# A change to a kernel

A Trainium2 kernel in raw Bass. Each change is traced through the code before it is run; then its result is given, and at the end why.

## The inputs

The reference program's inputs, by name, type and shape:

~~~text
L0_attn_x: float32 [1, 8192, 512]
L0_attn_wq: float32 [512, 512]
L0_attn_bq: float32 [512]
L0_attn_wk: float32 [512, 512]
L0_attn_bk: float32 [512]
L0_attn_wv: float32 [512, 512]
L0_attn_bv: float32 [512]
L0_attn_wbeta: float32 [512, 16]
L0_attn_bbeta: float32 [16]
L0_attn_wo: float32 [512, 512]
L0_attn_bo: float32 [512]
L0_attn_w1: float32 [512, 2048]
L0_attn_b1: float32 [2048]
L0_attn_w2: float32 [2048, 512]
L0_attn_b2: float32 [512]
L0_attn_ln1_scale: float32 [512]
L0_attn_ln2_scale: float32 [512]
L0_ffn_Win: float32 [512, 64]
L0_ffn_bin_: float32 [64]
L0_ffn_W1: float32 [64, 16]
L0_ffn_b1: float32 [64, 16]
L0_ffn_W2: float32 [64, 16]
L0_ffn_b2: float32 [64]
L0_ffn_Wout: float32 [64, 512]
L0_ffn_bout: float32 [512]
~~~

## The kernel

This version passes the check below. Parts that the changes do not touch are left out, as marked.

~~~python
import itertools
from contextlib import ExitStack
import concourse.bass as bass
import concourse.mybir as mybir
import numpy as np
F32 = mybir.dt.float32
F32R = mybir.dt.float32r
ALU = mybir.AluOpType
ACT = mybir.ActivationFunctionType
AX = mybir.AxisListType
P = 128
D = 512
NF = D // P
HEADS, HD = 16, 32
GROUPS = HEADS // 4
DFF = 2048
NM = DFF // P
TOK = 512
NB = TOK // P
SUP = 1024
CH = 32
NC = SUP // CH
NU = GROUPS * NC
TC = TOK // CH
TU = GROUPS * TC
P1, V1, K1, Q1, KT1 = range(5)
B2, P2, V2, K2, Q2 = range(5)
WIDE = 3 * CH
LN_EPS, RMS_EPS, NORM_EPS = 1e-5, 1e-6, 1e-6
SHORT = {"allow_slow_non_contiguous": True}
C_ID, C_GM, C_BD, C_EYE, C_POW, C_END = 0, 128, 192, 196, 228, 244
# ... lines 32 to 45 left out
    def __init__(self, sem):
        self.sem, self.count, self.work, self.waited = sem, 0, [], {}
    def do(self, issue, *waits):
        self.wait(*waits)
        self.count += 1
        self.work.append(("do", issue, None))
        return self.sem, self.count
    def wait(self, *waits):
        for w in waits:
            if w is None:
                continue
            if isinstance(w, list):
                self.wait(*w)
                continue
            sem, value = w
            if self.waited.get(id(sem), 0) < value:
                self.waited[id(sem)] = value
                self.work.append(("wait", sem, value))
    def dma(self, box, out, src, *waits, **kw):
        self.wait(*waits)
        box.count += 16
        self.work.append(("dma", (out, src, kw), box.sem))
        return box.sem, box.count
    def run(self, eng):
        for kind, what, arg in self.work:
            if kind == "wait":
                eng.wait_ge(what, arg)
            elif kind == "do":
                what(eng).then_inc(self.sem, 1)
            else:
                out, src, kw = what
                eng.dma_start(out, src, **kw).then_inc(arg, 16)
class Box:
    def __init__(self, sem):
        self.sem, self.count = sem, 0
def macaron(nc, a, consts, out, x1_d, z_d, heads_d, beta_d, lt_d):
    T = a["L0_attn_x"].shape[1]
    NT, NS = T // TOK, T // SUP
# ... lines 84 to 88 left out
    with top:
        def sem(name):
            return top.enter_context(nc.semaphore(name))
        def box(name):
            return Box(sem(name))
        pe, act, dve, pool, sp = (Lane(sem(f"s_{n}")) for n in ("pe", "act", "dve", "pool", "sp"))
        lanes = (pe, act, dve, pool, sp)
        def sbuf(stack, name, shape, dt=F32):
            return stack.enter_context(nc.sbuf_tensor(name, shape, dt))
        bank = [top.enter_context(nc.psum_tensor(f"bank{i}", [P, 512], F32)) for i in range(8)]
# ... lines 99 to 138 left out
            def ag(e):
                for b in range(NB):
                    r = e.bn_aggr(mv[:, b, :], stats[:, b, :])
                return r
# ... lines 143 to 148 left out
        def apply_norm(dst, src, rs, nm, got, freed):
            return [act.do(lambda e, b=b: e.activation(dst[:, b, :], src[:, b, :], ACT.Identity,
                                                       bias=nm[:, b:b + 1], scale=rs[:, b:b + 1]),
                           got, freed) for b in range(NB)]
        def apply_norm_block(dst, src, rs, nm, b, got, freed):
            return act.do(lambda e: e.activation(dst[:, b, :], src[:, b, :], ACT.Identity, bias=nm[:, b:b + 1],
                                                 scale=rs[:, b:b + 1]), got, freed)
        def turn(src, f, bk, got):
            def go(e):
                for b in range(NB):
                    r = e.transpose(bank[bk][:, b * P:(b + 1) * P], src[:, b, f * P:(f + 1) * P], ident)
                return r
            return pe.do(go, got, par, bank_read[bk])
        def hidden(xT, got, bk, relu, g, g_free, R, key, pace=2):
            def mm(e):
                for f in range(NF):
                    r = e.matmul(bank[bk][:, :], win[:, f, :], xT[:, f, :], start=f == 0, stop=f == NF - 1)
                return r
# ... lines 167 to 184 left out
        def ffn_out(g, got, buf, base, banks):
            done = []
            for b in range(NB):
                bk = banks[b % len(banks)]
                m = pe.do(lambda e, b=b, bk=bk: e.matmul(bank[bk][:, :], g[:, b * P:(b + 1) * P], wout[:, :],
                                                         start=True, stop=True), got, bank_read[bk])
                t = dve.do(lambda e, b=b, bk=bk: e.tensor_tensor(buf[:, b, :], bank[bk][:, :], buf[:, b, :],
                                                                 ALU.add), m, base)
                bank_read[bk] = t
                done.append(t)
            return done, m
        def add_row(buf, rowt, got):
            return [pool.do(lambda e, b=b: e.tensor_tensor(buf[:, b, :], buf[:, b, :], rowt[:, :], ALU.add),
                            got) for b in range(NB)]
        def load_split(pieces, stage, d_stage):
            ends = []
            free = [None] * len(stage)
            for i, (src, hi, lo) in enumerate(pieces):
                j = i % len(stage)
                s = stage[j]
                t = sp.dma(d_stage[j], s, src, free[j])
                th = act.do(lambda e, s=s, hi=hi: e.activation(hi, s, ACT.Copy), t)
                tl = dve.do(lambda e, s=s, hi=hi, lo=lo: e.tensor_tensor(lo, s, hi, ALU.subtract), th)
                free[j] = tl
                ends.append([th, tl])
            return ends
        def product(e, o, lhs, rhs, first, last):
            e.matmul(o, lhs[0], rhs[0], start=first, stop=False)
            e.matmul(o, lhs[0], rhs[1], start=False, stop=False)
            return e.matmul(o, lhs[1], rhs[0], start=False, stop=last)
        def flat(v):
            return v.rearrange("p u j -> p (u j)")
        def bd_build(lane, dst, src, n, *waits):
            return lane.do(lambda e: e.tensor_tensor(
                dst, src.unsqueeze(2).broadcast_to([P, n, 4, CH]),
                bdmask.unsqueeze(1).unsqueeze(3).broadcast_to([P, n, 4, CH]), ALU.mult), *waits)
        def bd_build_act(lane, dst, src, n, *waits):
            def go(e):
                for h in range(4):
                    r = e.activation(dst[:, :, h, :], src, ACT.Copy, scale=bdmask[:, h:h + 1])
                return r
            return lane.do(go, *waits)
        def barrier():
            now = [(ln.sem, ln.count) for ln in (pe, act, dve, pool) if ln.count]
            for ln in lanes:
                ln.wait(now)
        kinds = ("v", "q", "k")
        def projections():
            with ExitStack() as st:
# ... lines 234 to 276 left out
                X = [sbuf(st, f"X{i}", [P, NB, D]) for i in range(2)]
                Y = [sbuf(st, f"Y{i}", [P, NB, D]) for i in range(2)]
# ... lines 279 to 296 left out
                def front(t):
                    i = t % 2
                    got = sp.dma(d_x[i], X[i][:, :, :], x_v[t], x1_stored[i])
                    yield
                    tn = yield from layernorm(X[i], stats[0], mv[0], rs[0], nm[0], got, T1.get(("xn", t - 1)))
                    xn, xb = [], []
                    for b in range(NB):
                        xn += [apply_norm_block(Y[i], X[i], rs[0], nm[0], b, tn, T1.get(("hturn", t - 2)))]
                        xb += [dve.do(lambda e, b=b: e.tensor_tensor(X[i][:, b, :], X[i][:, b, :], boutb[:, :],
                                                                     ALU.add), xn[-1], half_b)]
                        T1["xn", t], T1["xb", t] = xn, xb
                        yield
                turn_banks = itertools.cycle((3, 4, 5))
                def turn_x(t, f):
                    i, bk = t % 2, next(turn_banks)
                    T1["xturn", t] = m = turn(Y[i], f, bk, T1["xn", t])
                    T1["xT", t] = bank_read[bk] = act.do(
                        lambda e: e.activation(xT[:, f, :], bank[bk][:, :], ACT.Copy), m, T1.get(("win", t - 1)))
                def s2(t):
                    return hidden(xT, T1["xT", t], next(turn_banks), relu, g[t % 2], T1.get(("wout", t - 2)), T1, t)
# ... lines 317 to 338 left out
                def turn_h(t, f):
                    hi, lo = hT
                    bk, free = next(turn_banks), T1.get(("proj", t - 1))
                    T1["hturn", t] = m = turn(Y[t % 2], f, bk, T1["h", t])
                    th = act.do(lambda e: e.activation(hi[:, f, :], bank[bk][:, :], ACT.Copy,
                                                       scale=ln1[:, f:f + 1]), m, free, tw)
                    T1["hT", t, f] = bank_read[bk] = dve.do(lambda e: e.scalar_tensor_tensor(
                        lo[:, f, :], bank[bk][:, :], ln1[:, f:f + 1], hi[:, f, :], ALU.mult, ALU.subtract),
                        m, th, free)
                def units(g4):
                    return slice(g4 * TC, (g4 + 1) * TC)
# ... lines 350 to 386 left out
                def store(t, kind, slot, g4, got):
                    u = units(g4)
                    stored[kind, g4] = sp.dma(d_hb[kind, g4], heads_d[t, :, slot, u, :], hb[:, slot, u, :], got)
                def prepare(t, g4):
                    u = units(g4)
                    K = hb[:, K1, u, :]
# ... lines 393 to 416 left out
                def spread(t, g4):
                    finish(prep[t, g4])
                    for u in range(g4 * TC, (g4 + 1) * TC, 4):
                        spread_four(t, u)
                def spread_four(t, u):
                    k = (u // 4) % 4
                    build, lane = (bd_build, pool) if k % 2 else (bd_build_act, act)
                    T1["bd", t, u // TC] = T1["bdk", k] = build(
                        lane, bdk[k][:, :, :, :], rawk[:, u:u + 4, :], 4, T1["kbT", t, u // TC],
                        T1.get(("bdu", k)))
                def gram(t, u):
                    k, g4 = (u // 4) % 4, u // TC
                    bk = 6 + k % 2
                    def mm(e):
                        for n in range(4):
                            r = e.matmul(bank[bk][:, n * WIDE:(n + 1) * WIDE].rearrange("p (s i) -> p s i", s=3),
                                         bdk[k][:, n, :, :].rearrange("p h j -> p (h j)"),
                                         hb[:, K1:KT1 + 1, u + n, :], start=True, stop=True)
                        return r
                    m = pe.do(mm, T1["bdk", k], T1["kT", t, g4], T1["q", t, g4], bank_read[bk])
                    T1["bdu", k] = m
                    gb = bank[bk][:, 0:4 * WIDE].rearrange("p (u s i) -> p u s i", s=3, i=CH)
                    t1 = dve.do(lambda e: e.tensor_tensor(
                        ltb[:, u:u + 4, :], gb[:, :, 2, :], gmask[:, 0:1, :].broadcast_to([P, 4, CH]), ALU.mult),
                        m, stored.get(("lt", g4)))
                    t2 = dve.do(lambda e: e.tensor_tensor(
                        hb[:, P1, u:u + 4, :], gb[:, :, 1, :], gmask[:, 1:2, :].broadcast_to([P, 4, CH]),
                        ALU.mult), m, stored.get(("p", g4)))
                    bank_read[bk] = [t1, t2]
                    T1["gram", t, g4] = m
# ... lines 447 to 450 left out
                def finish(*chains):
                    for c in chains:
                        for _ in c:
                            pass
# ... lines 455 to 464 left out
                def tick():
                    for c in list(chains):
                        if next(c, 0) == 0:
                            chains.remove(c)
                def project(t, kind, g4=0):
                    product_of(t, kind, g4)
                    if kind == "k":
                        prep[t, g4] = prepare(t, g4)
                        chains.append(prep[t, g4])
                    tick()
                def grams(t, u, n):
                    for m in range(n):
                        gram(t, u + 4 * m)
                for t in range(NT):
# ... lines 479 to 491 left out
                    for g4 in range(1, GROUPS):
                        if t:
                            grams(t - 1, g4 * TC, 2)
                        project(t, "v", g4)
                        if g4 == 1 and t + 1 < NT:
                            chains.append(x1_chain)
                        if t:
# ... lines 499 to 508 left out
                    for what, n in (("h", 0), ("h", 1), ("x", 0), ("g", 0), ("h", 2), ("g", 1), ("x", 1), ("h", 3),
                                    ("g", 2), ("x", 2), ("g", 3), ("x", 3)):
                        if what == "g":
                            gram(t, 4 * n)
                        elif what == "h" and t + 1 < NT:
                            turn_h(t + 1, n)
                        elif what == "x" and t + 2 < NT:
                            turn_x(t + 2, n)
                for g4 in range(1, GROUPS):
                    spread(NT - 1, g4)
                    grams(NT - 1, g4 * TC, 4)
                return [list(stored.values()), x1_stored]
        stored1 = projections()
        barrier()
        for ln in lanes:
            ln.wait(stored1)
        def delta():
            with ExitStack() as st:
                wo = sbuf(st, "wo_hi", [P, NF, D], F32R), sbuf(st, "wo_lo", [P, NF, D], F32R)
                bo = sbuf(st, "bo", [P, D])
                hd = [sbuf(st, f"hd{i}", [P, 5, TU, CH]) for i in range(2)]
                bg = [sbuf(st, f"bg2{i}", [P, TC, GROUPS]) for i in range(2)]
                lt = [sbuf(st, f"lt{i}", [P, NU, CH]) for i in range(2)]
                sysb = sbuf(st, "sysb", [P, CH, 4, CH])
                tmp = sbuf(st, "tmp", [P, 4 * 16 * 15])
                bdn = [sbuf(st, f"bdn{i}", [P, 4, 4, CH]) for i in range(2)]
                bdu = [sbuf(st, f"bdu{i}", [P, 4, 4, CH]) for i in range(2)]
                bdr = [sbuf(st, f"bdr{i}", [P, 4, 4, CH]) for i in range(2)]
                ur = [sbuf(st, f"ur{i}", [P, 4, 2, HD]) for i in range(2)]
                op = [sbuf(st, f"op{i}", [P, 4, 2, HD]) for i in range(3)]
                gt = [sbuf(st, f"gt{i}", [P, 4, CH]) for i in range(3)]
                psi = [sbuf(st, f"psi{i}", [P, 4, HD]) for i in range(3)]
                fi = [sbuf(st, f"fi{i}", [P, 4, HD]) for i in range(3)]
                sT = [sbuf(st, f"sT{i}", [P, 4, HD]) for i in range(2)]
                oT = [sbuf(st, f"oT{i}", [P, GROUPS, P]) for i in range(2)]
                oh = [(sbuf(st, f"oT_hi{i}", [P, GROUPS, P], F32R), sbuf(st, f"oT_lo{i}", [P, GROUPS, P], F32R))
                      for i in range(2)]
                x1b = [sbuf(st, f"x1b{i}", [P, D]) for i in range(2)]
                zb = [sbuf(st, f"zb{i}", [P, D]) for i in range(2)]
                stat2 = [sbuf(st, f"stat2{i}", [P, 6]) for i in range(2)]
                mv2 = [sbuf(st, f"mv2{i}", [P, 2]) for i in range(2)]
                rs2 = [sbuf(st, f"rs2{i}", [P, 1]) for i in range(2)]
                nm2 = [sbuf(st, f"nm2{i}", [P, 1]) for i in range(2)]
# ... lines 552 to 556 left out
                E = {}
                def load_tile(t):
                    i = t % 2
                    free = E.get(("tile", t - 2))
                    sp.dma(d_hd[i], hd[i][:, P2:Q2 + 1, :, :], heads_d[t], free)
                    got = sp.dma(d_hd[i], bg[i][:, :, :], beta_d[t], E.get(("hd", t - 2)))
                    E["hd", t] = [got]
                    yield
                    for g4 in range(GROUPS):
                        u = slice(g4 * TC, (g4 + 1) * TC)
                        E["hd", t] = [got, pool.do(lambda e, g4=g4, u=u: e.tensor_tensor(
                            hd[i][:, B2, u, :], hd[i][:, K2, u, :],
                            bg[i][:, :, g4:g4 + 1].broadcast_to([P, TC, HD]), ALU.mult), got, free)]
                        yield
                def solver(s):
                    L = lt[s % 2]
                    got = sp.dma(d_ltl[s % 2], L[:, :, :].rearrange("p (g c) i -> p g c i", g=GROUPS), lt_d[s],
                                 E.get(("lt", s - 2)))
                    yield DMA_WEIGHT
                    for i4 in range(0, CH, 4):
                        bk = 2 + (i4 // 4) % 2
                        def go(e, i4=i4, bk=bk):
                            for n in range(4):
                                r = e.transpose(bank[bk][:, n * P:(n + 1) * P], L[:, :, i4 + n], ident)
                            return r
                        m = pe.do(go, got, bank_read[bk])
                        ev = act.do(lambda e, i4=i4, bk=bk: e.activation(
                            sysb[:, i4:i4 + 4, :, :].rearrange("p i h j -> p (i h j)"), bank[bk][:, :], ACT.Copy),
                            m, E.get("back"))
                        bank_read[bk] = ev
                        yield TURN_WEIGHT
                    t = ev
                    N = sysb[:, :, :, :].rearrange("p i h j -> p h i j")
                    for j in range(1, CH - 1):
                        rows = CH - 1 - j
                        tt = tmp[:, 0:4 * rows * j].rearrange("p (h i k) -> p h i k", h=4, i=rows)
                        t = dve.do(lambda e, j=j, rows=rows, tt=tt: e.tensor_tensor(
                            tt, N[:, :, j + 1:CH, j:j + 1].broadcast_to([P, 4, rows, j]),
                            N[:, :, j:j + 1, 0:j].broadcast_to([P, 4, rows, j]), ALU.mult), t)
                        yield 4 * rows * j + 64
                        t = dve.do(lambda e, j=j, tt=tt: e.tensor_tensor(
                            N[:, :, j + 1:CH, 0:j], N[:, :, j + 1:CH, 0:j], tt, ALU.add), t)
                        yield 4 * rows * j + 64
                    for i4 in range(0, CH, 4):
                        bk = 2 + (i4 // 4) % 2
                        def back(e, i4=i4, bk=bk):
                            for n in range(4):
                                r = e.transpose(bank[bk][:, n * P:(n + 1) * P],
                                                sysb[:, i4 + n, :, :].rearrange("p h j -> p (h j)"), ident)
                            return r
                        m = pe.do(back, t, bank_read[bk])
                        ev = act.do(lambda e, i4=i4, bk=bk: e.activation(
                            L[:, :, i4:i4 + 4].rearrange("p u i -> p i u"),
                            bank[bk][:, :].rearrange("p (i u) -> p i u", i=4), ACT.Copy), m)
                        bank_read[bk] = ev
                        yield TURN_WEIGHT
                    E["back"] = m
                    E["nt", s] = ev
                DMA_WEIGHT, TURN_WEIGHT = 8192, 700
                total = DMA_WEIGHT + 2 * (CH // 4) * TURN_WEIGHT + 2 * sum(4 * (CH - 1 - j) * j + 64
                                                                           for j in range(1, CH - 1))
                share = total / (NC - 2)
                def advance(chain, weight):
                    while weight > 0:
                        weight -= next(chain, weight)
                    return weight
                def unit(b, c, n):
                    return b.rearrange("p (g c) j -> p g c j", g=GROUPS)[:, :, c % n, :]
                def lhs(b):
                    return b.rearrange("p h j -> p (h j)")
                UR, OUT_U, OUT_R = 4, 5, 1
                def wide(bk, n):
                    return bank[bk][:, n * WIDE:(n + 1) * WIDE].rearrange("p (s j) -> p s j", s=3)
                def narrow(bk):
                    return bank[bk][:, 0:4 * WIDE].rearrange("p (g s j) -> p g s j", g=4, s=3)
                def spread(c):
                    s, k = c // NC, c % 2
                    E["lt", s] = E["n", k] = bd_build_act(act, bdn[k][:, :, :, :], unit(lt[s % 2][:, :, :], c, NC),
                                                          4, E["nt", s], E.get(("bdn", k)))
                def products(c):
                    k, h = c % 2, hd[(c // TC) % 2]
                    def mm(e):
                        for n in range(4):
                            r = e.matmul(wide(UR, n), lhs(bdn[k][:, n, :, :]), h[:, V2:Q2 + 1, n * TC + c % TC, :],
                                         start=True, stop=True)
                        return r
                    m = pe.do(mm, E["n", k], bank_read[UR], E["hd", c // TC])
                    E["bdn", k] = m
                    t = dve.do(lambda e: e.tensor_tensor(
                        ur[k][:, :, :, :], narrow(UR)[:, :, 0:2, :],
                        h[:, V2:K2 + 1, :, :].rearrange("p s (g c) j -> p g s c j", g=GROUPS)[:, :, :, c % TC, :],
                        ALU.add), m, E.get(("bd", k)))
                    bank_read[UR] = t
                    r = bd_build(pool, bdr[k][:, :, :, :], ur[k][:, :, 1, :], 4, t, E.get(("out_r", k)))
                    u = bd_build(pool, bdu[k][:, :, :, :], ur[k][:, :, 0, :], 4, t, E.get(("out_u", k)))
                    E["bd", k] = [r, u]
                    E["bdr", k], E["bdu", k] = r, u
                def within_pe(c):
                    k, h = c % 2, hd[(c // TC) % 2]
                    def mm(bd, bk, made):
                        def go(e):
                            for n in range(4):
                                r = e.matmul(wide(bk, n), lhs(bd[k][:, n, :, :]), h[:, B2:V2 + 1, n * TC + c % TC, :],
                                             start=True, stop=True)
                            return r
                        return pe.do(go, made, E["hd", c // TC], bank_read[bk])
                    E["out_r", k] = mm(bdr, OUT_R, E["bdr", k])
                    E["out_u", k] = mm(bdu, OUT_U, E["bdu", k])
                def within_rest(c):
                    k, r, h = c % 2, c % 3, hd[(c // TC) % 2]
                    pu, pr = narrow(OUT_U), narrow(OUT_R)
                    tf = dve.do(lambda e: e.tensor_tensor(
                        fi[r][:, :, :], eye.unsqueeze(1).broadcast_to([P, 4, HD]), pr[:, :, B2, :],
                        ALU.subtract), E["out_r", k], E.get(("step", r)))
                    tg = dve.do(lambda e: e.tensor_tensor(gt[r][:, :, :], unit(h[:, Q2, :, :], c, TC),
                                                          pr[:, :, P2, :], ALU.subtract),
                                E["out_r", k], E.get(("sg", r)))
                    bank_read[OUT_R] = [tg, tf]
                    to = act.do(lambda e: e.activation(op[r][:, :, :, :], pu[:, :, B2:P2 + 1, :], ACT.Copy),
                                E["out_u", k], E.get(("o", r)), E.get(("psi", r)))
                    bank_read[OUT_U] = to
                    E["op", r], E["gt", r], E["fi", r] = to, tg, tf
                    E["tile", c // TC] = [E["out_u", k], tg]
                def turn_psi(c):
                    r = c % 3
                    E["psi", r] = dve.do(lambda e: e.transpose(psi[r][:, :, :], op[r][:, :, B2, :]), E["op", r],
                                         E.get(("st", r)))
                def tiles(e, bk, lhsT, rhs):
                    for n in range(4):
                        for h in range(4):
                            r = slice(32 * h, 32 * h + 32)
                            i = e.matmul(bank[bk][r, n * 32:(n + 1) * 32], lhsT[r, n, :], rhs[r, n, :],
                                         start=True, stop=True)
                    return i
                def step(c):
                    k, r = c % 2, c % 3
                    m = pe.do(lambda e: tiles(e, 6, fi[r], sT[k]), E["fi", r], E["state"], bank_read[6])
                    E["step", r] = m
                    E["state"] = E["st", r] = bank_read[6] = dve.do(lambda e: e.tensor_tensor(
                        sT[1 - k][:, :, :], bank[6][:, 0:P].rearrange("p (g d) -> p g d", g=4),
                        psi[r][:, :, :], ALU.add), m, E["psi", r], E.get(("sread", 1 - k)))
                def across_pe(c):
                    k, r = c % 2, c % 3
                    E["sg", r] = E["sread", k] = pe.do(lambda e: tiles(e, 7, sT[k], gt[r]), E["gt", r], bank_read[7])
                def across_rest(c):
                    r, o2 = c % 3, (c // 4) % 2
                    E["o", r] = E["oT", o2] = bank_read[7] = dve.do(lambda e: e.tensor_tensor(
                        oT[o2][:, :, (c % 4) * CH:(c % 4 + 1) * CH],
                        bank[7][:, 0:P].rearrange("p (g d) -> p g d", g=4),
                        op[r][:, :, P2, :], ALU.add), E["sg", r], E["op", r],
                        E.get(("oTr", o2)) if c % 4 == 0 else None)
                def residual(blk):
                    o2 = blk % 2
                    tx = sp.dma(d_x1b[o2], x1b[o2][:, :], x1_d[blk * P:(blk + 1) * P, :], E.get(("y", o2)))
                    yield
                    q = dve.do(lambda e: e.bn_stats(stat2[o2][:, :], x1b[o2][:, :]), tx)
                    q = dve.do(lambda e: e.bn_aggr(mv2[o2][:, :], stat2[o2][:, :]), q, E.get(("y", o2)))
                    q = pool.do(lambda e: e.tensor_scalar(rs2[o2][:, :], mv2[o2][:, 1:2], LN_EPS, None,
                                                          ALU.add), q, E.get(("y", o2)))
                    q = pool.do(lambda e: e.tensor_tensor(rs2[o2][:, :], rs2[o2][:, :], neg_half[:, 0:1],
                                                          ALU.pow), q)
                    yield
                    q = dve.do(lambda e: e.scalar_tensor_tensor(
                        nm2[o2][:, :], mv2[o2][:, 0:1], -1.0, rs2[o2][:, :], ALU.mult, ALU.mult), q)
                    y = act.do(lambda e: e.activation(zb[o2][:, :], x1b[o2][:, :], ACT.Identity,
                                                      bias=nm2[o2][:, 0:1], scale=rs2[o2][:, 0:1]),
                               q, E.get(("z", o2)))
                    E["y", o2] = y
                    yield
                    E["yb", o2] = pool.do(lambda e: e.tensor_tensor(zb[o2][:, :], zb[o2][:, :], bo[:, :],
                                                                    ALU.add), y, two)
                    yield
                def split_out(blk):
                    o2 = blk % 2
                    th = act.do(lambda e: e.activation(oh[o2][0][:, :, :], oT[o2][:, :, :], ACT.Copy),
                                E["oT", o2], E.get(("wo", o2)))
                    E["oh", o2] = E["oTr", o2] = pool.do(lambda e: e.tensor_tensor(
                        oh[o2][1][:, :, :], oT[o2][:, :, :], oh[o2][0][:, :, :], ALU.subtract), th,
                        E.get(("wo", o2)))
                def out_product(blk, f):
                    o2 = blk % 2
                    m = pe.do(lambda e: product(e, bank[0][:, :], (oh[o2][0][:, f, :], oh[o2][1][:, f, :]),
                                                (wo[0][:, f, :], wo[1][:, f, :]), f == 0, f == NF - 1),
                              E["oh", o2], wo_ready, bank_read[0] if f == 0 else None)
                    if f == NF - 1:
                        E["wo", o2] = m
                        t = dve.do(lambda e: e.tensor_tensor(zb[o2][:, :], bank[0][:, :], zb[o2][:, :], ALU.add),
                                   m, E["yb", o2])
                        bank_read[0] = t
                        E["z", o2] = sp.dma(d_z[o2], z_d[blk * P:(blk + 1) * P, :], zb[o2][:, :], t)
                first = solver(0)
                next(first)
                for _ in load_tile(0):
                    pass
                d_st2 = [box(f"d_st2{i}") for i in range(4)]
                wo_ready = load_split([(a["L0_attn_wo"][k * P:(k + 1) * P, :], wo[0][:, k, :], wo[1][:, k, :])
                                       for k in range(NF)], [b[:, :] for b in x1b + zb], d_st2)
                E["y", 0] = E["y", 1] = E["z", 0] = E["z", 1] = wo_ready
                two = sp.dma(d_wo, bo[:, :], row(a["L0_attn_bo"], D))
                E["state"] = dve.do(lambda e: e.memset(sT[0][:, :, :], 0.0))
                for _ in first:
                    pass
                steps, credit = iter(()), 0
                ahead = load_tile(1)
                chunks = NS * NC
                spread(0)
                for c in range(chunks + 8):
                    if c % NC == 0 and c // NC + 1 < NS:
                        steps, credit = solver(c // NC + 1), 0
                    if c % NC == NC - 1:
                        for _ in steps:
                            pass
                    if c % 4 == 2 and (c - 6) // 4 >= 0 and (c - 6) // 4 < chunks // 4:
                        res = residual((c - 6) // 4)
                    if 3 <= c < chunks + 3:
                        step(c - 3)
                    if c < chunks:
                        products(c)
                    if 3 <= c < chunks + 3:
                        across_pe(c - 3)
                    if 1 <= c <= chunks:
                        within_pe(c - 1)
                    if c + 1 < chunks:
                        spread(c + 1)
                    if c >= 8:
                        out_product((c - 8) // 4, (c - 8) % 4)
                    credit = advance(steps, credit + share / 2)
                    if 1 <= c <= chunks:
                        within_rest(c - 1)
                    if 3 <= c < chunks + 3:
                        across_rest(c - 3)
                        if c % 4 == 2:
                            split_out((c - 6) // 4)
                    credit = advance(steps, credit + share / 2)
                    if 1 <= c <= chunks:
                        turn_psi(c - 1)
                    if c % TC == 2 and c // TC >= 1 and c // TC + 1 < NT:
                        ahead = load_tile(c // TC + 1)
                    if c % TC in (2, 8, 9, 10, 11, 12):
                        next(ahead, 0)
                    if c >= 6:
                        next(res, 0)
                return [E["z", 0], E["z", 1]]
        stored2 = delta()
        barrier()
        for ln in lanes:
            ln.wait(stored2)
        def dense():
            with ExitStack() as st:
                w1 = sbuf(st, "w1_hi", [P, NF, DFF], F32R), sbuf(st, "w1_lo", [P, NF, DFF], F32R)
                w2 = sbuf(st, "w2_hi", [P, NM, D], F32R), sbuf(st, "w2_lo", [P, NM, D], F32R)
                b1m = sbuf(st, "b1m", [P, NM])
                ln2 = sbuf(st, "ln2", [P, NF])
                b2b = sbuf(st, "b2b", [P, D])
                hT = sbuf(st, "h2_hi", [P, NF, TOK], F32R), sbuf(st, "h2_lo", [P, NF, TOK], F32R)
                xT = sbuf(st, "x2T", [P, NF, TOK])
                Z = [sbuf(st, f"Z{i}", [P, NB, D]) for i in range(2)]
                H = sbuf(st, "H", [P, NB, D])
# ... lines 815 to 821 left out
                ss = sbuf(st, "ss3", [P, NB])
                relu = [dict(t=sbuf(st, f"relu3{i}", [P, TOK]), read=None) for i in range(2)]
                d_w = box("d_w3")
                d_Z = [box(f"d_Z{i}") for i in range(2)]
                d_out = [box(f"d_out{i}") for i in range(2)]
                d_H = box("d_H")
                R = {}
                def load_z(t):
                    return sp.dma(d_Z[t % 2], Z[t % 2][:, :, :], z_v[t], R.get(("out", t - 2)))
# ... lines 831 to 834 left out
                def rms(t):
                    z, got = Z[t % 2], R["z", t]
                    for b in range(NB):
                        q = act.do(lambda e, b=b: e.activation(H[:, b, :], z[:, b, :], ACT.Square,
                                                               accum_out=ss[:, b:b + 1]), got, R.get("xturn"),
                                   R.get("x1z"), R.get("hs"))
                        if b == 1:
                            yield
                    q = dve.do(lambda e: e.tensor_scalar(ss[:, :], ss[:, :], 1.0 / D, RMS_EPS, ALU.mult, ALU.add), q)
                    q = pool.do(lambda e: e.tensor_tensor(ss[:, :], ss[:, :], neg_half, ALU.pow), q)
                    yield
                    R["hs"] = [dve.do(lambda e, b=b: e.tensor_scalar(H[:, b, :], z[:, b, :], ss[:, b:b + 1], None,
                                                                     ALU.mult), q) for b in range(NB)]
                    yield
                def turn_h(f):
                    bk = 6 + f % 2
                    R["hturn"] = m = turn(H, f, bk, R["hs"])
                    th = act.do(lambda e: e.activation(hT[0][:, f, :], bank[bk][:, :], ACT.Copy,
                                                       scale=ln2[:, f:f + 1]), m, R.get("up_pe"), tw)
                    R["hT", f] = bank_read[bk] = dve.do(lambda e: e.scalar_tensor_tensor(
                        hT[1][:, f, :], bank[bk][:, :], ln2[:, f:f + 1], hT[0][:, f, :], ALU.mult, ALU.subtract),
                        th, R.get("up_pe"))
                def residual(t):
                    z = Z[t % 2]
                    got = sp.dma(d_H, H[:, :, :], x1_v[t], R.get("xturn"), R["hturn"])
                    yield
                    yield
                    ends, sums = [], []
                    for b in range(NB):
                        q = pool.do(lambda e, b=b: e.tensor_tensor(z[:, b, :], z[:, b, :], H[:, b, :], ALU.add),
                                    got, R["hs"])
                        sums.append(q)
                        ends.append(pool.do(lambda e, b=b: e.tensor_tensor(z[:, b, :], z[:, b, :], b2b[:, :],
                                                                           ALU.add), q, tw))
                        R["x1z"], R["sb", t] = sums, ends
                        if b == 1:
                            yield
                def mlp_up(m):
                    bk, k = m % 2, m % 2
                    c = slice(m * P, (m + 1) * P)
                    for f in range(NF):
                        t = pe.do(lambda e, f=f: product(e, bank[bk][:, :], (w1[0][:, f, c], w1[1][:, f, c]),
                                                         (hT[0][:, f, :], hT[1][:, f, :]), f == 0, f == NF - 1),
                                  R["hT", f], w1_ready[m // 4], bank_read[bk] if f == 0 else None)
                    R["up_pe"] = t
                    t = act.do(lambda e: e.activation(gl[k][:, :], bank[bk][:, :], ACT.Gelu_apprx_tanh,
                                                      bias=b1m[:, m:m + 1]), t, R.get(("gl", k)))
                    bank_read[bk] = t
                    th = act.do(lambda e: e.activation(gh[k][0][:, :], gl[k][:, :], ACT.Copy), t, R.get(("gh", k)))
                    tl = dve.do(lambda e: e.tensor_tensor(gh[k][1][:, :], gl[k][:, :], gh[k][0][:, :], ALU.subtract),
                                th, R.get(("gh", k)))
                    R["gl", k], R["up", m] = tl, tl
                def mlp_down(m):
                    k = m % 2
                    def mm(e):
                        for b in range(NB):
                            r = product(e, bank[2 + b][:, :], [x[:, b * P:(b + 1) * P] for x in gh[k]],
                                        (w2[0][:, m, :], w2[1][:, m, :]), m == 0, m == NM - 1)
                        return r
                    t = pe.do(mm, R["up", m], w2_ready[m], bank_read[2:6] if m == 0 else None)
                    R["gh", k], R["down"] = t, t
                def x2(t):
                    z, ends = Z[t % 2], []
                    for b in range(NB):
                        q = dve.do(lambda e, b=b: e.tensor_tensor(z[:, b, :], bank[2 + b][:, :], z[:, b, :], ALU.add),
                                   R["down"], R["sb", t])
                        bank_read[2 + b] = q
                        ends.append(q)
                    R["x2", t] = ends
                def ffn(t):
                    z = Z[t % 2]
                    tn = yield from layernorm(z, stats, mv, rs, nm, R["x2", t], R.get("xn"))
                    R["xn"] = xn = []
                    xb = []
                    for b in range(NB):
                        xn.append(apply_norm_block(H, z, rs, nm, b, tn, [R["hturn"], R.get("xturn"), R.get("x1z")]))
                        xb.append(pool.do(lambda e, b=b: e.tensor_tensor(z[:, b, :], z[:, b, :], boutb[:, :],
                                                                         ALU.add), xn[-1]))
                        if b == 1:
                            yield
                    yield
                    for f in range(NF):
                        bk = 6 + f % 2
                        R["xturn"] = m = turn(H, f, bk, xn)
                        R["xT"] = bank_read[bk] = act.do(lambda e, f=f, bk=bk: e.activation(
                            xT[:, f, :], bank[bk][:, :], ACT.Copy), m, R.get(("win", 0)))
                        if f % 2:
                            yield
                    yield from hidden(xT, R["xT"], 6, relu, g, R.get("wout"), R, 0, pace=4)
                    ends = []
                    for b in range(NB):
                        bk = 6 + b % 2
                        R["wout"] = m = pe.do(lambda e, b=b, bk=bk: e.matmul(
                            bank[bk][:, :], g[:, b * P:(b + 1) * P], wout[:, :], start=True, stop=True),
                            R["g", 0], bank_read[bk])
                        q = dve.do(lambda e, b=b, bk=bk: e.tensor_tensor(z[:, b, :], bank[bk][:, :], z[:, b, :],
                                                                         ALU.add), m, xb)
                        bank_read[bk] = q
                        ends.append(q)
                        if b % 2:
                            yield
                    R["out", t] = sp.dma(d_out[t % 2], out_v[t], z[:, :, :], ends)
                def finish(*chains):
                    for c in chains:
                        for _ in c:
                            pass
                finish(rms(0))
                for f in range(NF):
                    turn_h(f)
                stage = [xT[:, f, :] for f in range(NF)] + [Z[1][:, b, :] for b in range(NB)]
                d_st3 = [box(f"d_st3{i}") for i in range(len(stage))]
                pieces = []
                for n in range(4):
                    c = slice(n * D, (n + 1) * D)
                    pieces += [(a["L0_attn_w1"][k * P:(k + 1) * P, c], w1[0][:, k, c], w1[1][:, k, c])
                               for k in range(NF)]
                pieces += [(a["L0_attn_w2"][m * P:(m + 1) * P, :], w2[0][:, m, :], w2[1][:, m, :])
                           for m in range(NM)]
                split = load_split(pieces, stage, d_st3)
                w1_ready, w2_ready = [split[4 * n:4 * n + 4] for n in range(4)], split[16:]
                R["out", -1] = R["win", 0] = split[-8:]
                for t in range(NT):
                    after = ffn(t - 1) if t else iter(())
                    left = [after]
                    for m in range(NM):
                        mlp_up(m)
                        if m == NM - 1 and t + 1 < NT:
                            finish(*left, ahead)
                            turn_h(0)
                            turn_h(1)
                        if m:
                            mlp_down(m - 1)
                        if m == 6:
                            left.append(residual(t))
                        for chain in left:
                            next(chain, 0)
                        if m == 10 and t + 1 < NT:
                            finish(*left)
                            R["z", t + 1] = load_z(t + 1)
                            ahead = rms(t + 1)
                        if m >= 13 and t + 1 < NT:
                            next(ahead, 0)
                    if t + 1 < NT:
                        turn_h(2)
                        turn_h(3)
                    else:
                        finish(*left)
                    mlp_down(NM - 1)
                    x2(t)
                finish(ffn(NT - 1))
# ... lines 985 to 989 left out
        def _(eng):
            sp.run(eng)
        @block.scalar
        def _(eng):
            act.run(eng)
        @block.vector
        def _(eng):
            dve.run(eng)
        @block.gpsimd
        def _(eng):
            pool.run(eng)
        @block.tensor
        def _(eng):
            pe.run(eng)
_INS = ['L0_attn_x', 'L0_attn_wq', 'L0_attn_bq', 'L0_attn_wk', 'L0_attn_bk', 'L0_attn_wv', 'L0_attn_bv',
        'L0_attn_wbeta', 'L0_attn_bbeta', 'L0_attn_wo', 'L0_attn_bo', 'L0_attn_w1', 'L0_attn_b1', 'L0_attn_w2',
        'L0_attn_b2', 'L0_attn_ln1_scale', 'L0_attn_ln2_scale', 'L0_ffn_Win', 'L0_ffn_bin_', 'L0_ffn_W1',
        'L0_ffn_b1', 'L0_ffn_W2', 'L0_ffn_b2', 'L0_ffn_Wout', 'L0_ffn_bout']
def kernel(**inputs):
# ... lines 1009 to 1015 left out
    for name in _INS:
        v = _np.ascontiguousarray(inputs[name])
        arrays[f"in_{name}"] = v
        args[name] = nc.dram_tensor(f"in_{name}", v.shape, _mybir.dt.from_np(v.dtype), kind="ExternalInput").ap()
    arrays["consts"] = shape_constants()
    consts = nc.dram_tensor("consts", arrays["consts"].shape, f32, kind="ExternalInput").ap()
    shape = inputs['L0_attn_x'].shape
    T = shape[1]
    out = nc.dram_tensor("out", shape, f32, kind="ExternalOutput").ap()
    x1_d = nc.dram_tensor("x1_scratch", (T, D), f32).ap()
    z_d = nc.dram_tensor("z_scratch", (T, D), f32).ap()
    heads_d = nc.dram_tensor("heads_scratch", (T // TOK, P, 4, TU, CH), f32).ap()
    beta_d = nc.dram_tensor("beta_scratch", (T // TOK, P, TC, GROUPS), f32).ap()
    lt_d = nc.dram_tensor("lt_scratch", (T // SUP, P, GROUPS, NC, CH), f32).ap()
# ... lines 1030 to 1033 left out
~~~

## The check

Each version is built for the chip and then run in the instruction-level simulator with its race detector on. The run must end, and the outputs must be finite and agree with the reference within bounds. A version can fail by a data race, a semaphore race, a deadlock, NaN or inf, wrong values, a read of memory that it has not written, or a refusal by the build. The simulator fills memory that was never written with NaN and refuses most reads of bytes that still belong to an earlier tile. The race detector takes semaphore waits and drains, with what follows from them, as order. Queue order serves between TensorE's matmuls and transposes, except in the row-tile case below; on another engine it does not order a compute instruction's write after an earlier compute instruction's read, whatever the distance. It also counts as data races, when nothing orders them, two engines on one PSUM bank and 32-partition quadrant, reads included; two matmuls from different row tiles of one tiling mode into one bank and quadrant; and two Pool instructions in which different Q7 cores both read or both write the same 16 partitions, the cores being counted from each operand's start partition. A wait on an engine's compute instruction covers its earlier compute instructions. Most reads of SBUF or PSUM bytes last written under another tensor's name are refused, padding included.

## Change 1, to the kernel above

~~~diff
--- before.py
+++ after.py
@@ -530,10 +530,10 @@
                 bg = [sbuf(st, f"bg2{i}", [P, TC, GROUPS]) for i in range(2)]
                 lt = [sbuf(st, f"lt{i}", [P, NU, CH]) for i in range(2)]
                 sysb = sbuf(st, "sysb", [P, CH, 4, CH])
-                tmp = sbuf(st, "tmp", [P, 4 * 16 * 15])
+                tmp = sbuf(st, "tmp", [P, 4, 16 * 15])
                 bdn = [sbuf(st, f"bdn{i}", [P, 4, 4, CH]) for i in range(2)]
-                bdu = [sbuf(st, f"bdu{i}", [P, 4, 4, CH]) for i in range(2)]
-                bdr = [sbuf(st, f"bdr{i}", [P, 4, 4, CH]) for i in range(2)]
+                bdu = [sbuf(st, f"bdu{i}", [P, 4, 4, CH]) for i in range(3)]
+                bdr = [sbuf(st, f"bdr{i}", [P, 4, 4, CH]) for i in range(3)]
                 ur = [sbuf(st, f"ur{i}", [P, 4, 2, HD]) for i in range(2)]
                 op = [sbuf(st, f"op{i}", [P, 4, 2, HD]) for i in range(3)]
                 gt = [sbuf(st, f"gt{i}", [P, 4, CH]) for i in range(3)]
@@ -585,17 +585,21 @@
                             m, E.get("back"))
                         bank_read[bk] = ev
                         yield TURN_WEIGHT
-                    t = ev
+                    parts = [(dve, slice(0, 4))] if s else [(dve, slice(0, 3)), (pool, slice(3, 4))]
+                    t = [ev] * len(parts)
                     N = sysb[:, :, :, :].rearrange("p i h j -> p h i j")
                     for j in range(1, CH - 1):
                         rows = CH - 1 - j
-                        tt = tmp[:, 0:4 * rows * j].rearrange("p (h i k) -> p h i k", h=4, i=rows)
-                        t = dve.do(lambda e, j=j, rows=rows, tt=tt: e.tensor_tensor(
-                            tt, N[:, :, j + 1:CH, j:j + 1].broadcast_to([P, 4, rows, j]),
-                            N[:, :, j:j + 1, 0:j].broadcast_to([P, 4, rows, j]), ALU.mult), t)
+                        tt = tmp[:, :, 0:rows * j].rearrange("p h (i k) -> p h i k", i=rows)
+                        for n, (lane, hs) in enumerate(parts):
+                            nh = hs.stop - hs.start
+                            t[n] = lane.do(lambda e, j=j, rows=rows, tt=tt, hs=hs, nh=nh: e.tensor_tensor(
+                                tt[:, hs], N[:, hs, j + 1:CH, j:j + 1].broadcast_to([P, nh, rows, j]),
+                                N[:, hs, j:j + 1, 0:j].broadcast_to([P, nh, rows, j]), ALU.mult), t[n])
                         yield 4 * rows * j + 64
-                        t = dve.do(lambda e, j=j, tt=tt: e.tensor_tensor(
-                            N[:, :, j + 1:CH, 0:j], N[:, :, j + 1:CH, 0:j], tt, ALU.add), t)
+                        for n, (lane, hs) in enumerate(parts):
+                            t[n] = lane.do(lambda e, j=j, tt=tt, hs=hs: e.tensor_tensor(
+                                N[:, hs, j + 1:CH, 0:j], N[:, hs, j + 1:CH, 0:j], tt[:, hs], ALU.add), t[n])
                         yield 4 * rows * j + 64
                     for i4 in range(0, CH, 4):
                         bk = 2 + (i4 // 4) % 2
@@ -634,7 +638,7 @@
                     E["lt", s] = E["n", k] = bd_build_act(act, bdn[k][:, :, :, :], unit(lt[s % 2][:, :, :], c, NC),
                                                           4, E["nt", s], E.get(("bdn", k)))
                 def products(c):
-                    k, h = c % 2, hd[(c // TC) % 2]
+                    k, r3, h = c % 2, c % 3, hd[(c // TC) % 2]
                     def mm(e):
                         for n in range(4):
                             r = e.matmul(wide(UR, n), lhs(bdn[k][:, n, :, :]), h[:, V2:Q2 + 1, n * TC + c % TC, :],
@@ -647,12 +651,12 @@
                         h[:, V2:K2 + 1, :, :].rearrange("p s (g c) j -> p g s c j", g=GROUPS)[:, :, :, c % TC, :],
                         ALU.add), m, E.get(("bd", k)))
                     bank_read[UR] = t
-                    r = bd_build(pool, bdr[k][:, :, :, :], ur[k][:, :, 1, :], 4, t, E.get(("out_r", k)))
-                    u = bd_build(pool, bdu[k][:, :, :, :], ur[k][:, :, 0, :], 4, t, E.get(("out_u", k)))
+                    r = bd_build(pool, bdr[r3][:, :, :, :], ur[k][:, :, 1, :], 4, t, E.get(("out_r", r3)))
+                    u = bd_build(pool, bdu[r3][:, :, :, :], ur[k][:, :, 0, :], 4, t, E.get(("out_u", r3)))
                     E["bd", k] = [r, u]
-                    E["bdr", k], E["bdu", k] = r, u
+                    E["bdr", r3], E["bdu", r3] = r, u
                 def within_pe(c):
-                    k, h = c % 2, hd[(c // TC) % 2]
+                    k, h = c % 3, hd[(c // TC) % 2]
                     def mm(bd, bk, made):
                         def go(e):
                             for n in range(4):
@@ -663,20 +667,20 @@
                     E["out_r", k] = mm(bdr, OUT_R, E["bdr", k])
                     E["out_u", k] = mm(bdu, OUT_U, E["bdu", k])
                 def within_rest(c):
-                    k, r, h = c % 2, c % 3, hd[(c // TC) % 2]
+                    r, h = c % 3, hd[(c // TC) % 2]
                     pu, pr = narrow(OUT_U), narrow(OUT_R)
                     tf = dve.do(lambda e: e.tensor_tensor(
                         fi[r][:, :, :], eye.unsqueeze(1).broadcast_to([P, 4, HD]), pr[:, :, B2, :],
-                        ALU.subtract), E["out_r", k], E.get(("step", r)))
+                        ALU.subtract), E["out_r", r], E.get(("step", r)))
                     tg = dve.do(lambda e: e.tensor_tensor(gt[r][:, :, :], unit(h[:, Q2, :, :], c, TC),
                                                           pr[:, :, P2, :], ALU.subtract),
-                                E["out_r", k], E.get(("sg", r)))
+                                E["out_r", r], E.get(("sg", r)))
                     bank_read[OUT_R] = [tg, tf]
                     to = act.do(lambda e: e.activation(op[r][:, :, :, :], pu[:, :, B2:P2 + 1, :], ACT.Copy),
-                                E["out_u", k], E.get(("o", r)), E.get(("psi", r)))
+                                E["out_u", r], E.get(("o", r)), E.get(("psi", r)))
                     bank_read[OUT_U] = to
                     E["op", r], E["gt", r], E["fi", r] = to, tg, tf
-                    E["tile", c // TC] = [E["out_u", k], tg]
+                    E["tile", c // TC] = [E["out_u", r], tg]
                 def turn_psi(c):
                     r = c % 3
                     E["psi", r] = dve.do(lambda e: e.transpose(psi[r][:, :, :], op[r][:, :, B2, :]), E["op", r],
@@ -760,42 +764,50 @@
                 ahead = load_tile(1)
                 chunks = NS * NC
                 spread(0)
-                for c in range(chunks + 8):
+                OWN, STEP = 2, 4
+                DONE = 3 + STEP
+                def ready_block(c, lag):
+                    blk, at = divmod(c - DONE - lag, 4)
+                    return (blk, at) if 0 <= blk < chunks // 4 else (None, at)
+                res = iter(())
+                for c in range(chunks + DONE - 3 + 5):
                     if c % NC == 0 and c // NC + 1 < NS:
                         steps, credit = solver(c // NC + 1), 0
                     if c % NC == NC - 1:
                         for _ in steps:
                             pass
-                    if c % 4 == 2 and (c - 6) // 4 >= 0 and (c - 6) // 4 < chunks // 4:
-                        res = residual((c - 6) // 4)
-                    if 3 <= c < chunks + 3:
-                        step(c - 3)
+                    own, across = 0 <= c - OWN < chunks, 0 <= c - STEP < chunks
+                    blk, at = ready_block(c, 0)
+                    if at == 0 and blk is not None:
+                        res = residual(blk)
+                    if across:
+                        step(c - STEP)
                     if c < chunks:
                         products(c)
-                    if 3 <= c < chunks + 3:
-                        across_pe(c - 3)
-                    if 1 <= c <= chunks:
-                        within_pe(c - 1)
+                    if across:
+                        across_pe(c - STEP)
+                    if own:
+                        within_pe(c - OWN)
                     if c + 1 < chunks:
                         spread(c + 1)
-                    if c >= 8:
-                        out_product((c - 8) // 4, (c - 8) % 4)
+                    out_blk, f = ready_block(c, 2)
+                    if out_blk is not None:
+                        out_product(out_blk, f)
                     credit = advance(steps, credit + share / 2)
-                    if 1 <= c <= chunks:
-                        within_rest(c - 1)
-                    if 3 <= c < chunks + 3:
-                        across_rest(c - 3)
-                        if c % 4 == 2:
-                            split_out((c - 6) // 4)
+                    if own:
+                        within_rest(c - OWN)
+                    if across:
+                        across_rest(c - STEP)
+                    if at == 0 and blk is not None:
+                        split_out(blk)
                     credit = advance(steps, credit + share / 2)
-                    if 1 <= c <= chunks:
-                        turn_psi(c - 1)
+                    if own:
+                        turn_psi(c - OWN)
                     if c % TC == 2 and c // TC >= 1 and c // TC + 1 < NT:
                         ahead = load_tile(c // TC + 1)
                     if c % TC in (2, 8, 9, 10, 11, 12):
                         next(ahead, 0)
-                    if c >= 6:
-                        next(res, 0)
+                    next(res, 0)
                 return [E["z", 0], E["z", 1]]
         stored2 = delta()
         barrier()
@@ -948,10 +960,11 @@
                     c = slice(n * D, (n + 1) * D)
                     pieces += [(a["L0_attn_w1"][k * P:(k + 1) * P, c], w1[0][:, k, c], w1[1][:, k, c])
                                for k in range(NF)]
-                pieces += [(a["L0_attn_w2"][m * P:(m + 1) * P, :], w2[0][:, m, :], w2[1][:, m, :])
-                           for m in range(NM)]
+                    pieces += [(a["L0_attn_w2"][m * P:(m + 1) * P, :], w2[0][:, m, :], w2[1][:, m, :])
+                               for m in range(4 * n, 4 * n + 4)]
                 split = load_split(pieces, stage, d_st3)
-                w1_ready, w2_ready = [split[4 * n:4 * n + 4] for n in range(4)], split[16:]
+                w1_ready = [split[8 * n:8 * n + 4] for n in range(4)]
+                w2_ready = [split[8 * (m // 4) + 4 + m % 4] for m in range(NM)]
                 R["out", -1] = R["win", 0] = split[-8:]
                 for t in range(NT):
                     after = ffn(t - 1) if t else iter(())
~~~

### Trace

1. The diff, hunk by hunk.
- `tmp` goes from `[P, 960]` to `[P, 4, 240]`. `bdu` and `bdr` go from 2 to 3 slots of 2048 bytes each.
- `solver`: in s=0 the elimination splits over heads, DVE taking 0:3 and Pool 3:4. Later s stays on DVE. `t` becomes a list.
- `products`: `bdr`, `bdu` and the keys `bdr`, `bdu`, `out_r`, `out_u` are indexed by `c % 3`.
- `within_pe` and `within_rest` use the same modulus 3.
- Main loop: `within` lags by OWN=2 (was 1), `step`/`across` by STEP=4 (was 3), and residual, split and out shift by one. Trip count is chunks+9.
- `dense`: `pieces` interleaves w1 and w2, with new index formulas.

2. `tmp` shape. `rows*j = (31-j)*j` peaks at j=15 or 16 with 240, exactly the width. `rearrange("p h (i k) -> p h i k", i=rows)` leaves h at stride 240 and gives three free dims, as before. `tt[:, hs]` is a partial index; `heads_d[t]` indexes partially too.

3. Does the head split race? For j=1, DVE writes `tt[:, 0:3]` (elements 0 to 719 of `tmp`) and Pool writes `tt[:, 3:4]` (720 on). Each then adds into `N[:, hs, j+1:CH, 0:j]`. In `sysb` (i, h, j) the heads interleave at stride 32 elements, but the bytes are disjoint. Every operand of the mult and the add carries the same `hs`, so no head reads another. Within a lane, each instruction waits on `t[n]`: add waits for mult, and the next mult waits for add. That covers both RAW on `N` and WAR on `tmp`.

4. Are the split's ends ordered? Both entries of `t` start as `ev`, the last ACT evacuation, and a wait on it covers the earlier seven. `pe.do(back, t, ...)` passes a list, and `wait` recurses on lists, so PE waits for both lanes. Solver 1 writes `sysb` after `E["back"]`, and its DVE mult into `tmp[:, 3]` waits on an ACT instruction that waited for that PE instruction, which waited for Pool. The chain closes at `m, E.get("back")`.

5. Is Pool legal here? Both operands are SBUF fp32 and `tensor_tensor` mult/add is elementwise. All operands start at partition 0, so each Q7 core keeps its own 16 partitions. The Trainium skill's GPSIMD page says consecutive Pool instructions are no barrier between cores; here the semaphore waits exist and the cores do not cross. The lambda binds `j, rows, tt, hs, nh` as defaults, so nothing is late-bound.

6. Space. Growth is 4096 bytes. The `delta` list adds to wo 16384, bo 2048, hd 81920, bg 512, lt 32768, sysb 16384, tmp 3840, bdn 4096, bdu 6144, bdr 6144, ur 2048, op 3072, gt/psi/fi 4608, sT 1024, oT 4096, oh 8192, x1b/zb 8192, small 80: 201552. The common buffers above it are in omitted lines, so no total forms. The printed part of `dense` reaches 65536+65536+80+2048+16384+8192+16384+8192+4096 (relu) = 186448 plus ss 16. Its omitted lines hold at least `gl`, `gh` and `g`, which at [P, 512] per slot would be 14336, about 200.8 KB. `dense` thus sits beside the new `delta` on the same common base and is already accepted, so no refusal can be shown.

7. `bdr`/`bdu` slots. At trip c, `products(c)` writes slot c%3 and waits `E["out_r", r3]`, set by `within_pe(c-3)` at trip c-1. Trip 0,1,2: None. Trip 3: slot 0 waits on `within_pe(0)`, issued at trip 2. At trip c `within_pe(c-2)` reads slot (c-2)%3, whose key was set at trip c-2; trips c-1 and c set the other two. `bd_build` writes the whole slot, so the third slot is written under its own name before any read.

8. Is `ur` still two deep safely? It is written at `products(c)` after `E["bd", c%2]`, the two Pool builds of c-2. Its only readers are those builds. Closed.

9. `fi`, `gt`, `op`, `psi` at r=c%3. They are written at trip c+2 and consumed at trip c+4, distance 2 in three slots, as with lags 1 and 3. Middle trip 20: `step(16)` reads slot 1 with `E["fi",1]` from trip 18; `within_rest(18)` writes slot 0 after `E["step",0]` of chunk 15, issued at trip 19. `turn_psi(18)` writes psi slot 0 after `E["st",0]` of chunk 15. `op` slot 0 waits for `E["o",0]` of chunk 15 and `E["psi",0]`. All set before use.

10. State. `step(c)` waits `E["state"]` on PE; `across_pe(c)` follows on the same queue and reads the same `sT[k]`, so that wait covers it. The write into `sT[1-k]` waits `sread` of chunk c-1. Banks 6 and 7 keep their `bank_read` waits; banks 1, 4 and 5 likewise keep theirs.

11. Does the longer lag let `load_tile` overwrite a tile still read? At trip 18, `load_tile(2)` is created and advanced, taking `E["tile", 0]`. `within_rest(15)` ran at trip 17 and left `[out_u(15), tg(15)]` there; trip 18 writes key 1. PE's `out_u` covers `products` matmuls and `out_r`; `tg` covers earlier DVE reads of `hd`. The old Pool write of B2 precedes `out_u` through `E["hd", ...]`. The margin is one trip, and it is enough. `E["hd", 1]` is complete at trip 11, before `products(16)`.

12. Blocks. `ready_block(c, 0)` gives at=0 at c=4·blk+7, when `across_rest(4·blk+3)` has just run; `split_out` comes after it in the trip. Out products run at 4·blk+9 to 4·blk+12. Last block: split at chunks+3, where `across` still holds for chunk chunks-1; out ends at chunks+8, the final trip of `range(chunks+9)`. Negative values give a negative `blk`, hence None.

13. `residual(blk)` advances at trips 4·blk+7, 8, 9, 10. `yb` is set at +10, and f=3 reads it at +12. The ACT write of `zb` at +9 waits `E["z", o2]`, made by block blk-2 at 4·blk+4. `across_rest` at c%4==0 waits `oTr` of blk-2, already set. `res = iter(())` serves the early trips.

14. `solver` and `spread`. The drain at c%32==31 still precedes `spread(c+1)`, and `E["lt", s-2]` is final at trip 32(s-1)-2, before `solver(s)` starts. `bdn` remains at distance two.

15. `dense`. For n the pieces are w1 at 8n..8n+3 and w2 for m=4n..4n+3 at 8n+4..8n+7. `split[8*(m//4)+4+m%4]` gives m=0→4, m=5→13, m=15→31, correct. `w1_ready[m//4]` covers columns m*128 within block n. There are eight stage slots, so `split[-8:]` still holds the last use of each slot, protecting `xT` and `Z[1]`.

16. Can a cycle form? Every wait takes a count already emitted in the one Python emission order, so each queue waits only on earlier entries. No deadlock arises from slots or list waits.

17. Weighing: no fault met. The riskiest new access is Pool's work on head 3 of `sysb` and `tmp` beside DVE, closed by the common `hs` slices and by `pe.do(back, t, ...)` waiting on both lanes. The three-slot `bdr` is closed by `E.get(("out_r", r3))`. What remains uncertain is the uncounted SBUF base. A pass is forecast.

Verdict before the run: it passes the check (chance of passing: 88 in 100).

### Result

The version passed the check.

## Why change 1 passed

A near version failed with a data race:

~~~text
RaceCondition: Single-core race (core 0)
WRITE(tmp) without proper synchronization with prior op READ(tmp) which is Pool instruction #366, but this WRITE is only synchronized with Pool instructions through #360.
Prior Instruction I-18342 :  PL TensorTensor wait:S[s_pool]>=360 out=[dt.float32@sysb_set+352:[[4096, 128], [128, 30]]] in=[dt.float32@sysb_set+352:[[4096, 128], [128, 30]], dt.float32@tmp_set+90:[[960, 128], [1, 30]]] op=AluOpType.add  update:S[s_pool]++1
[cut]
~~~

From that version to this one:

~~~diff
--- before.py
+++ after.py
@@ -531,5 +531,5 @@
                 lt = [sbuf(st, f"lt{i}", [P, NU, CH]) for i in range(2)]
                 sysb = sbuf(st, "sysb", [P, CH, 4, CH])
-                tmp = sbuf(st, "tmp", [P, 4 * 16 * 15])
+                tmp = sbuf(st, "tmp", [P, 4, 16 * 15])
                 bdn = [sbuf(st, f"bdn{i}", [P, 4, 4, CH]) for i in range(2)]
                 bdu = [sbuf(st, f"bdu{i}", [P, 4, 4, CH]) for i in range(3)]
@@ -591,5 +591,5 @@
                     for j in range(1, CH - 1):
                         rows = CH - 1 - j
-                        tt = tmp[:, 0:4 * rows * j].rearrange("p (h i k) -> p h i k", h=4, i=rows)
+                        tt = tmp[:, :, 0:rows * j].rearrange("p h (i k) -> p h i k", i=rows)
                         for n, (lane, hs) in enumerate(parts):
                             nh = hs.stop - hs.start
~~~

The split over heads holds because `tmp` is now `[P, 4, 16 * 15]` and `tt = tmp[:, :, 0:rows * j]`, which gives each head a fixed row of 240 elements. `rows * j` peaks at 240, so on every trip DVE's heads 0 to 2 stay inside elements 0 to 719 and Pool's head 3 inside 720 to 959. Each lane chains only through its own `t[n]`; nothing orders DVE against Pool inside the loop, so disjoint bytes are the whole protection.

The near version packed the heads with `tmp[:, 0:4 * rows * j]`, so the head stride was `rows * j` and moved with j. At j=1 head 3 lay at 90 to 119: the message's Pool add reads `tmp_set+90` with 30 elements, and `sysb_set+352` is head 3 at row 2. At j=2 the stride is 58 and DVE's three heads fill 0 to 173, over those bytes. The writer is not printed; it is likely DVE's j=2 mult, whose `t[0]` does not wait for the Pool add.

In the kernel before the change all four heads ran on DVE, each instruction waiting on the single `t`. The deciding rule, applied in the message, is that a write needs to be ordered, by semaphore waits and drains with what follows from them, after an earlier read of the same bytes on another engine.

On a chip. No chip run of this version is shown, and a pass in the simulator leaves that open.

The trace in hindsight. The forecast was right. Step 3 decided it, with step 2's fixed stride of 240: disjoint `tmp` regions and one chain per lane. Step 3 is false in one detail: "For j=1, DVE writes `tt[:, 0:3]` (elements 0 to 719 of `tmp`)". At j=1 it writes 30 elements from each of 0, 240 and 480, the last being 509, and Pool writes 720 to 749; 0 to 719 is the bound over all j. It did not test what a j-dependent stride would do.

Step 6 rested on left-out lines: the common buffers, and guessed sizes for `gl`, `gh` and `g`. The pass settles that the build found space.

To carry over. When a loop's work on a shared scratch buffer is split between two engines that are not ordered with each other, check that each engine's region stays disjoint from the other's across different trips, not only within one trip; a stride that depends on the loop index can break this.
